# A change to a kernel

A Trainium2 kernel in Tile for eight cores. Each change is traced through the code before it is run; then its result is given, and at the end why.

## The inputs

From the reference program:

~~~python
kernel_name = 'mk_adaln_d1_jaxref_r4_b88a9c'
~~~

The reference program's inputs, by name, type and shape, before any split over the cores:

~~~text
L0_attn_x: bfloat16 [8, 512, 256]
L0_attn_in_proj_w: bfloat16 [1024, 256]
L0_attn_conv_w: bfloat16 [512, 4]
L0_attn_conv_b: bfloat16 [512]
L0_attn_x_proj_w: bfloat16 [48, 512]
L0_attn_dt_proj_w: bfloat16 [512, 16]
L0_attn_dt_proj_b: bfloat16 [512]
L0_attn_A_log: bfloat16 [512, 16]
L0_attn_D: bfloat16 [512]
L0_attn_out_proj_w: bfloat16 [256, 512]
L0_attn_ln1_w: bfloat16 [256]
L0_attn_ln1_b: bfloat16 [256]
L0_attn_ffn_w1: bfloat16 [512, 256]
L0_attn_ffn_b1: bfloat16 [512]
L0_attn_ffn_w2: bfloat16 [256, 512]
L0_attn_ffn_b2: bfloat16 [256]
L0_attn_ln2_w: bfloat16 [256]
L0_attn_ln2_b: bfloat16 [256]
L0_ffn_gate_w: bfloat16 [256, 8]
L0_ffn_gate_b: bfloat16 [8]
L0_ffn_w1: bfloat16 [8, 256, 1024]
L0_ffn_b1: bfloat16 [8, 1024]
L0_ffn_w2: bfloat16 [8, 1024, 256]
L0_ffn_b2: bfloat16 [8, 256]
L0_c: bfloat16 [8, 256]
L0_wmod: bfloat16 [256, 1536]
~~~

## The kernel

This version passes the check below. Parts that the changes do not touch are left out, as marked.

~~~python
from contextlib import ExitStack
import concourse.tile as tile
from concourse import bass, mybir
AF = mybir.ActivationFunctionType
ALU = mybir.AluOpType
F32 = mybir.dt.float32
BF = mybir.dt.bfloat16
I32 = mybir.dt.int32
ET = mybir.EngineType
P = 128
L = 512
DM = 256
DI = 512
DS = 16
NE = 8
FF = 1024
CH = [(0, 256), (256, 256)]
STEP = 512
HC = 256
def input_shard_spec():
    ax = ("core_a", "core_b", "hbm")
    return {"L0_attn_x": (ax, None, None), "L0_c": (ax, None)}
def kernel(tc, ins, outs):
# ... lines 24 to 31 left out
    act, vec, pool, pe, sp = nc.scalar, nc.vector, nc.gpsimd, nc.tensor, nc.sync
    def rows(ap):
        return ap.rearrange("(r f) -> r f", f=P)
    with tc.sbuf_pool(name="const", bufs=1) as cp, \
         tc.tile_pool(name="dram", bufs=1, space=bass.MemoryType.DRAM) as dp, \
# ... lines 37 to 43 left out
        def pre(shape=(P, 512), dt=F32):
            return ppps.tile(list(shape), dt, name="pre", tag="pre")
        x_sb = [cp.tile([P, 2, DM], BF, name=f"x_sb{i}") for i in range(2)]
        cT = pp.tile([P, 2], BF, name="cT")
        wmA = pp.tile([P, 2, 512], BF, name="wmA")
        inw = pp.tile([P, 4, DM], BF, name="inw")
        inz = pp.tile([P, 4, DM], BF, name="inz")
        convw = pp.tile([P, 16], BF, name="convw")
        vecA = pp.tile([8, P], BF, name="vecA")
        vecB = pp.tile([12, P], BF, name="vecB")
        xpw = pp.tile([48, DI], BF, name="xpw")
        dtw = pp.tile([P, 4, DS], BF, name="dtw")
        alog = pp.tile([P, 4, DS], BF, name="alog")
        gatew = cp.tile([P, 2, NE], BF, name="gatew")
        gateb = cp.tile([P, NE], BF, name="gateb")
        fb2 = cp.tile([P, DM], BF, name="fb2")
        fb2r = cp.tile([1, DM], BF, name="fb2r")
        b1s = cp.tile([P, FF], BF, name="b1s")
        b2s = cp.tile([P, DM], BF, name="b2s")
        w1 = cp.tile([P, NE, 2, FF], BF, name="w1")
        w2 = cp.tile([P, NE, 8, DM], BF, name="w2")
        ident = cp.tile([P, P], BF, name="ident")
        e0 = cp.tile([P, P], BF, name="e0")
        ones = cp.tile([P, P], BF, name="ones")
        upper = cp.tile([P, P], BF, name="upper")
        iota1 = cp.tile([P, P], BF, name="iota1")
        sel = cp.tile([P, NE, P], BF, name="sel")
        maskT = cp.tile([P, P], BF, name="maskT")
        heT = [cp.tile([P, 8, P], BF, name=f"heT{i}") for i in range(2)]
        hg = [cp.tile([P, 2, P], BF, name=f"hg{i}") for i in range(2)]
        dA = [cp.tile([P, STEP], F32, name=f"dA{i}") for i in range(6)]
        nhalf = pp.tile([P, 2], F32, name="nhalf")
        st0 = pp.tile([P, 4, 6], F32, name="st0")
        mv0 = pp.tile([P, 4, 2], F32, name="mv0")
        rs0 = pp.tile([P, 2, 2], F32, name="rs0")
        xh = pp.tile([P, 4, DM], BF, name="xh")
        vTA = cp.tile([P, 8], F32, name="vTA")
        vTB = cp.tile([P, 12], F32, name="vTB")
        b30 = cp.tile([P, 4], F32, name="b30")
        c30 = cp.tile([P, 1], F32, name="c30")
        ci = cp.tile([1, 4], I32, name="ci")
        yTs = [cp.tile([P, 2, P], BF, name=f"yTs{i}") for i in range(2)]
        eps = cp.tile([P, 2], F32, name="eps")
        b99 = cp.tile([P, 4], F32, name="b99")
        b1c = cp.tile([P, 4], BF, name="b1c")
        sc_bf = cp.tile([P, 2], BF, name="sc_bf")
        modA = pp.tile([P, 4], F32, name="modA")
        hT = [cp.tile([P, L], BF, name=f"hT{k}") for k in range(2)]
        dconv = pp.tile([P, 16, P], BF, name="dconv")
        WxT = pp.tile([P, 2, DI], BF, name="WxT")
        WzT = pp.tile([P, 2, DI], BF, name="WzT")
        xpT = pp.tile([P, 4, 48], BF, name="xpT")
        dtT = cp.tile([DS, DI], BF, name="dtT")
        xr = [pp.tile([P, L + 4], BF, name=f"xr{b}") for b in range(4)]
        xsT = [cp.tile([P, 4, HC], BF, name=f"xsT{c}") for c in range(2)]
        xdT = [cp.tile([48, HC], BF, name=f"xdT{c}") for c in range(2)]
        ygT = [cp.tile([P, L], BF, name=f"ygT{b}") for b in range(4)]
        cdram = dp.tile([DS, L], BF, name="cdram")
        CB = cp.tile([P, 2, DS, HC], BF, name="CB", tag="CB")
        Btok = [cp.tile([P, 2, DS], F32, name=f"Btok{c}") for c in range(2)]
        diagB = [[cp.tile([P, 8, P], BF, name=f"diagB{s}{h}") for h in range(2)] for s in range(4)]
        A = cp.tile([P, 4, DS], F32, name="A")
        dt = [[cp.tile([P, HC], F32, name=f"dt{c}{b}") for b in range(4)] for c in range(2)]
        uT = [[cp.tile([P, 2, P], BF, name=f"uT{c}{b}") for b in range(4)] for c in range(2)]
        diagD = cp.tile([P, 4, P], BF, name="diagD")
        outT = cp.tile([P, 4, DM], BF, name="outT")
        w1T = cp.tile([P, 2, DI], BF, name="w1T")
        w2T = cp.tile([P, 4, DM], BF, name="w2T")
        RT = cp.tile([P, 2, DM], BF, name="RT")
        G = cp.tile([P, DM], F32, name="G")
        gbr = cp.tile([P, DM], F32, name="gbr")
        cb1 = cp.tile([P, DM], F32, name="cb1")
        sbr = cp.tile([P, DM], F32, name="sbr")
        xB = cp.tile([P, 4, DM], F32, name="xB")
        hl = [cp.tile([P, DS], F32, name=f"hl{b}") for b in range(4)]
        outst = cp.tile([P, 4, DM], BF, name="outst")
        VB = {"D": 0, "ln1_w": 4, "ln1_b": 6, "ffn_b1": 8}
        def vcol(nm, i):
            if nm in VB:
                return vTB[:, VB[nm] + i:VB[nm] + i + 1]
            j = {"conv_b": 0, "dt_proj_b": 4}[nm] + i
            return vTA[:, j:j + 1]
        def cs(c):
            return slice(c * HC, (c + 1) * HC)
# ... lines 128 to 148 left out
        for b in range(4):
            pool.memset(xr[b][:, 0:3], 0.0)
        for tl in (gateb, fb2, b1s, b2s, e0, sel, maskT):
            vec.memset(tl[:], 0.0)
        for i in range(6):
            vec.memset(dA[i][:].rearrange("p (a t) -> p a t", t=P)[:, :, 0:1], 0.0)
# ... lines 155 to 161 left out
        def warmup(n):
            for _ in range(n):
                pe.matmul(out=warm[:], lhsT=ident[:], rhs=ident[:].unsqueeze(1).to_broadcast([P, 4, P]),
                          start=True, stop=True)
# ... lines 166 to 191 left out
        def trw(dst, src_, k, eng):
            pw = pre((P, DI), BF)
            for b in range(4):
                pe.transpose(out=pw[:, b * P:(b + 1) * P], in_=src_[:, b, k * P:(k + 1) * P], identity=ident[:])
            (eng.copy if eng is act else eng.tensor_copy)(out=dst[:, k, :], in_=pw[:])
        trw(WxT, inw, 0, act)
        trw(WxT, inw, 1, act)
        def mk_hT(c):
            pt = [pre((P, HC), BF) for _ in range(2)]
            for s in range(2):
                for k in range(2):
                    pe.transpose(out=pt[k][:, s * P:(s + 1) * P], in_=xh[:, 2 * c + s, k * P:(k + 1) * P], identity=ident[:])
            vec.tensor_scalar(out=hT[0][:, cs(c)], in0=pt[0][:], scalar1=modA[:, 0:1], scalar2=modA[:, 2:3],
                              op0=ALU.mult, op1=ALU.add)
            act.activation(out=hT[1][:, cs(c)], in_=pt[1][:], func=AF.Identity, scale=modA[:, 1:2], bias=modA[:, 3:4])
        def in_x(c):
            for b in range(4):
                px = pre((P, HC))
                for k in range(2):
                    pe.matmul(out=px[:], lhsT=WxT[:, k, b * P:(b + 1) * P], rhs=hT[k][:, cs(c)],
                              start=(k == 0), stop=(k == 1))
                if b % 2:
                    act.copy(out=xr[b][:, 3 + c * HC:3 + (c + 1) * HC], in_=px[:])
                else:
                    vec.tensor_copy(out=xr[b][:, 3 + c * HC:3 + (c + 1) * HC], in_=px[:])
        def conv(c):
            for b in range(4):
                px = pre((P, HC))
                for t in range(4):
                    pe.matmul(out=px[:], lhsT=dconv[:, 4 * b + t, :], rhs=xr[b][:, c * HC + t:(c + 1) * HC + t],
                              start=(t == 0), stop=(t == 3))
                act.activation(out=xsT[c][:, b, :], in_=px[:], func=AF.Silu, bias=vcol("conv_b", b))
# ... lines 224 to 238 left out
        def mk_diagB(s, h):
            pool.affine_select(out=diagB[s][h][:],
                               in_=Btok[s // 2][:, s % 2, 8 * h:8 * h + 8].unsqueeze(2).to_broadcast([P, 8, P]),
                               compare_op=ALU.is_equal, fill=0.0, base=0, pattern=[[0, 8], [-1, P]],
                               channel_multiplier=1)
# ... lines 244 to 249 left out
        vec.tensor_copy(out=vTA[:], in_=pvA[:])
# ... lines 251 to 255 left out
        vec.tensor_copy(out=xpT[:], in_=pxp[:])
# ... lines 257 to 269 left out
        vec.tensor_scalar(out=b30[:], in0=vTA[:, 4:8], scalar1=-1.0, scalar2=30.0, op0=ALU.mult, op1=ALU.add)
# ... lines 271 to 273 left out
        vec.tensor_copy(out=dtT[:], in_=pdt[:])
        act.activation(out=A[:], in_=alog[:], func=AF.Exp)
        vec.tensor_scalar(out=A[:], in0=A[:], scalar1=-1.0, scalar2=None, op0=ALU.mult)
        def dt_path(alloc, wk, c, b, fast=False):
            pd = alloc((P, HC))
            pe.matmul(out=pd[:], lhsT=dtT[:, b * P:(b + 1) * P], rhs=xdT[c][0:DS, :], start=True, stop=True)
            m = wk.tile([P, HC], F32, name="spm", bufs=1)
            act.activation(out=m[:], in_=pd[:], func=AF.Relu, scale=-1.0, bias=b30[:, b:b + 1])
            act.activation(out=m[:], in_=m[:], func=AF.Exp, scale=-1.0, bias=c30[:, 0:1])
            act.activation(out=m[:], in_=m[:], func=AF.Ln, bias=1.0)
            yield
            vec.scalar_tensor_tensor(out=dt[c][b][:], in0=pd[:], scalar=vcol("dt_proj_b", b), in1=m[:],
                                     op0=ALU.add, op1=ALU.max)
            yield
            u = wk.tile([P, HC], BF, name="u", bufs=1)
            (vec if fast else pool).tensor_tensor(out=u[:], in0=dt[c][b][:], in1=xsT[c][:, b, :], op=ALU.mult)
            yield
            pu = alloc((P, HC), BF)
            for s in range(2):
                pe.transpose(out=pu[:, s * P:(s + 1) * P], in_=u[:, s * P:(s + 1) * P], identity=ident[:])
            act.copy(out=uT[c][b][:], in_=pu[:].rearrange("p (s d) -> p s d", s=2))
            yield
        for _ in dt_path(pre, pp, 0, 0, fast=True):
# ... lines 297 to 301 left out
        vec.tensor_copy(out=vTB[:], in_=pvB[:])
# ... lines 303 to 306 left out
        prep.__exit__(None, None, None)
        pbig = stack.enter_context(tc.psum_pool(name="big", bufs=3, reuse_waits="tile"))
        py = stack.enter_context(tc.psum_pool(name="py", bufs=1, reuse_waits="tile"))
        pps = stack.enter_context(tc.psum_pool(name="ps", bufs=3, reuse_waits="tile"))
        sc = stack.enter_context(tc.sbuf_pool(name="scan", bufs=4, reuse_waits="tile"))
        tail = [0]
        def ps(shape=(P, 512), dt=F32):
            if tail[0]:
                tail[0] += 1
                if tail[0] % 2:
                    return pbig.tile(list(shape), dt, name="big", tag="big")
            return pps.tile(list(shape), dt, name="ps", tag="ps")
        latep = tc.sbuf_pool(name="late", bufs=1, reuse_waits="tile")
        lp = latep.__enter__()
        outw = lp.tile([P, 2, DI], BF, name="outw")
        fw1 = lp.tile([P, 4, DM], BF, name="fw1")
        fw2 = lp.tile([P, 2, DI], BF, name="fw2")
        wmG = lp.tile([P, 2, 4, DM], BF, name="wmG")
        ln2bc = lp.tile([P, 2, DM], BF, name="ln2bc")
        gab = lp.tile([P, 2, DM], F32, name="gab")
        sg = lp.tile([P, 2, DM], F32, name="sg")
# ... lines 328 to 398 left out
        steps = []
        for c, (t0, T) in enumerate(CH):
            ng = STEP // T
            for b in range(4):
                for q in range(DS // ng):
                    steps.append((c, b, q))
        N = len(steps)
        hs, hcs, pbs, yps, cgs = {}, {}, {}, {}, {}
        def dAv(i):
            T = CH[steps[i][0]][1]
            return dA[i % 6][:].rearrange("p (a t) -> p a t", t=T)
        def exps(i):
            if i >= N:
                return
            c, b, q = steps[i]
            t0, T = CH[c]
            ng = STEP // T
            lo = t0 % HC
            v = dAv(i)
            for j in range(ng):
                n = ng * q + j
                act.activation(out=v[:, j, 1:T], in_=dt[t0 // HC][b][:, lo + 1:lo + T], func=AF.Exp, scale=A[:, b, n:n + 1])
        def dbx(i):
            if i >= N:
                return
            c, b, q = steps[i]
            t0, T = CH[c]
            ng = STEP // T
            sb = T // P
            if c and b == 0 and q == 0:
                d0 = sc.tile([P, 4, DS], F32, name="d0", bufs=1)
                for bb in range(4):
                    pool.tensor_tensor(out=d0[:, bb, :], in0=A[:, bb, :],
                                       in1=dt[t0 // HC][bb][:, t0 % HC:t0 % HC + 1].to_broadcast([P, DS]), op=ALU.mult)
                act.activation(out=d0[:], in_=d0[:], func=AF.Exp)
                cgs[c] = d0
            if c and q == 0:
                cg = sc.tile([P, DS], BF, name="cg", bufs=2)
                pool.tensor_tensor(out=cg[:], in0=cgs[c][:, b, :], in1=hl[b][:], op=ALU.mult)
                cgs[c, b] = cg
            pb_ = pbig.tile([P, ng, T], F32, name="big", tag="big")
            n0 = ng * q
            for s2 in range(sb):
                s = t0 // P + s2
                pe.matmul(out=pb_[:, :, s2 * P:(s2 + 1) * P], lhsT=uT[s // 2][b][:, s % 2, :],
                          rhs=diagB[s][n0 // 8][:, n0 % 8:n0 % 8 + ng, :],
                          start=(s2 == 0), stop=(s2 == sb - 1 and not c))
            if c:
                pe.matmul(out=pb_[:, :, 0], lhsT=ident[:], rhs=cgs[c, b][:, n0:n0 + ng], start=False, stop=True)
            pbs[i] = pb_
        def scan(i):
            c, b, q = steps[i]
            T = CH[c][1]
            h = sc.tile([P, STEP // T, T], BF, name="h")
            vec.tensor_tensor_scan(out=h[:].rearrange("p a t -> p (a t)"), data0=dA[i % 6][:],
                                   data1=pbs.pop(i)[:].rearrange("p a t -> p (a t)"),
                                   initial=0.0, op0=ALU.mult, op1=ALU.add)
            hs[i] = h
        def hmul(i):
            if i < 0 or i >= N:
                return
            c, b, q = steps[i]
            t0, T = CH[c]
            ng = STEP // T
            h = hs.pop(i)
            if c + 1 < len(CH):
                act.copy(out=hl[b][:, ng * q:ng * q + ng], in_=h[:, :, T - 1])
            hc = sc.tile([P, ng, T], BF, name="hc")
            (vec if i % 6 == 5 else pool).tensor_tensor(out=hc[:], in0=h[:], in1=CB[:, t0 // HC, ng * q:ng * q + ng, t0 % HC:t0 % HC + T], op=ALU.mult)
            hcs[i] = hc
        def ysum(i):
            if i < 0 or i >= N:
                return
            c, b, q = steps[i]
            t0, T = CH[c]
            ng = STEP // T
            if q == 0:
                yps[b] = py.tile([P, T], F32, name="yp")
                pe.matmul(out=yps[b][:], lhsT=diagD[:, b, :], rhs=xsT[t0 // HC][:, b, t0 % HC:t0 % HC + T], start=True, stop=False)
            hc = hcs.pop(i)
            last = q == DS // ng - 1
            for j in range(ng):
                pe.matmul(out=yps[b][:], lhsT=ident[:], rhs=hc[:, j, :], start=False, stop=(last and j == ng - 1))
            return last
        def yg(i):
            c, b, q = steps[i]
            t0, T = CH[c]
            vec.tensor_tensor(out=ygT[b][:, t0:t0 + T], in0=yps[b][:], in1=ygT[b][:, t0:t0 + T], op=ALU.mult)
        def rstd(mv, k, sb):
            r_ = wp.tile([P, 2], F32, name="rstd")
            act.activation(out=r_[:, 0:sb], in_=mv[:, 0:sb, 1], func=AF.Ln, bias=eps[:, k:k + 1])
            act.activation(out=r_[:, 0:sb], in_=r_[:, 0:sb], func=AF.Exp, scale=-0.5)
            return r_
        def stats(src_, sb):
            st = wp.tile([P, 2, 6], F32, name="st")
            mv = wp.tile([P, 2, 2], F32, name="mv")
            for s2 in range(sb):
                vec.bn_stats(out=st[:, s2, :], in_=src_[:, s2, :])
            for s2 in range(sb):
                vec.bn_aggr(out=mv[:, s2, :], in_=st[:, s2, :])
            return mv
        units = {}
        def post(c):
# ... lines 502 to 504 left out
            for s2 in range(sb):
# ... lines 506 to 509 left out
                for b in range(4):
                    pe.matmul(out=pa[:, s2, :], lhsT=ygT[b][:, ts:ts + P], rhs=outT[:, b, :], start=False, stop=(b == 3))
            mv = stats(pa, sb)
            yield
            r_ = rstd(mv, 0, sb)
            xh1 = wp.tile([P, sb, DM], BF, name="xh1")
            for s2 in range(sb):
                vec.tensor_scalar(out=xh1[:, s2, :], in0=pa[:, s2, :], scalar1=mv[:, s2, 0:1], scalar2=r_[:, s2:s2 + 1],
                                  op0=ALU.subtract, op1=ALU.mult)
            yield
            h1T = wp.tile([P, 2, T], BF, name="h1T")
            pt = ps((P, 2, T), BF)
            for k in range(2):
                for s2 in range(sb):
                    pe.transpose(out=pt[:, k, s2 * P:(s2 + 1) * P], in_=xh1[:, s2, k * P:(k + 1) * P], identity=ident[:])
            for k in range(2):
                act.activation(out=h1T[:, k, :], in_=pt[:, k, :], func=AF.Identity, scale=vcol("ln1_w", k),
                               bias=vcol("ln1_b", k))
            yield
            fT = wp.tile([P, 4, T], BF, name="fT")
            for f2 in range(2):
                pf = ps((P, 2, T))
                for f in range(2):
                    fb = 2 * f2 + f
                    for k in range(2):
                        pe.matmul(out=pf[:, f, :], lhsT=w1T[:, k, fb * P:(fb + 1) * P], rhs=h1T[:, k, :],
                                  start=(k == 0), stop=(k == 1))
                for f in range(2):
                    fb = 2 * f2 + f
                    act.activation(out=fT[:, fb, :], in_=pf[:, f, :], func=AF.Relu, scale=0.99, bias=b99[:, fb:fb + 1])
                yield
            pf2 = ps((P, sb, DM))
            for s2 in range(sb):
                sl = slice(s2 * P, (s2 + 1) * P)
                pe.matmul(out=pf2[:, s2, :], lhsT=e0[:], rhs=fb2[:], start=True, stop=False)
                for k in range(2):
                    pe.matmul(out=pf2[:, s2, k * P:(k + 1) * P], lhsT=h1T[:, k, sl], rhs=ident[:], start=False, stop=False)
                    pe.matmul(out=pf2[:, s2, :], lhsT=h1T[:, k, sl], rhs=RT[:, k, :], start=False, stop=False)
                for fb in range(4):
                    pe.matmul(out=pf2[:, s2, :], lhsT=fT[:, fb, sl], rhs=w2T[:, fb, :], start=False, stop=(fb == 3))
            mv = stats(pf2, sb)
            x1 = wp.tile([P, sb, DM], F32, name="x1")
            for s2 in range(sb):
                vec.scalar_tensor_tensor(out=x1[:, s2, :], in0=pf2[:, s2, :], scalar=mv[:, s2, 0:1], in1=G[:],
                                         op0=ALU.subtract, op1=ALU.mult)
            yield
            r_ = rstd(mv, 0, sb)
            for s2 in range(sb):
                vec.scalar_tensor_tensor(out=x1[:, s2, :], in0=x1[:, s2, :], scalar=r_[:, s2:s2 + 1],
                                         in1=xB[:, t0 // P + s2, :], op0=ALU.mult, op1=ALU.add)
            mv = stats(x1, sb)
            h3f = wp.tile([P, sb, DM], F32, name="h3f")
            for s2 in range(sb):
                vec.scalar_tensor_tensor(out=h3f[:, s2, :], in0=x1[:, s2, :], scalar=mv[:, s2, 0:1], in1=cb1[:],
                                         op0=ALU.subtract, op1=ALU.mult)
            yield
            r_ = rstd(mv, 1, sb)
            h3 = wp.tile([P, sb, DM], BF, name="h3")
            for s2 in range(sb):
                vec.scalar_tensor_tensor(out=h3[:, s2, :], in0=h3f[:, s2, :], scalar=r_[:, s2:s2 + 1], in1=sbr[:],
                                         op0=ALU.mult, op1=ALU.add)
            units[c] = (x1, h3)
            yield
        def moe(c, s2, un):
            t0, T = CH[c]
            x1, h3 = units[c]
            h3T = wp.tile([P, 2, P], BF, name="h3T")
            pt = ps((P, 2, P), BF)
            for k in range(2):
                pe.transpose(out=pt[:, k, :], in_=h3[:, s2, k * P:(k + 1) * P], identity=ident[:])
# ... lines 580 to 582 left out
            for k in range(2):
                pe.matmul(out=pl[:], lhsT=h3T[:, k, :], rhs=gatew[:, k, :], start=(k == 0), stop=False)
            pe.matmul(out=pl[:], lhsT=e0[:], rhs=gateb[:], start=False, stop=True)
            m8 = wp.tile([P, 8], F32, name="m8")
            vec.max(out=m8[:], in_=pl[:])
            mask = wp.tile([P, NE], BF, name="mask")
            vec.tensor_scalar(out=mask[:], in0=pl[:], scalar1=m8[:, 1:2], scalar2=None, op0=ALU.is_ge)
            yield
            pc = ps((P, 2, NE))
            pe.matmul(out=pc[:, 0, :], lhsT=upper[:], rhs=mask[:], start=True, stop=True)
            pe.matmul(out=pc[:, 1, :], lhsT=ones[:], rhs=mask[:], start=True, stop=True)
            pmt = ps((NE, P), BF)
            pe.transpose(out=pmt[:], in_=mask[:], identity=ident[:])
            cnt = wp.tile([1, NE], I32, name="cnt")
            vec.tensor_scalar(out=cnt[:], in0=pc[0:1, 1, :], scalar1=1.0, scalar2=None, op0=ALU.max)
            posm = wp.tile([P, NE], BF, name="posm")
            vec.tensor_tensor(out=posm[:], in0=pc[:, 0, :], in1=mask[:], op=ALU.mult)
            S = wp.tile([P, NE, P], BF, name="S")
            vec.tensor_tensor(out=S[:], in0=iota1[:].unsqueeze(1).to_broadcast([P, NE, P]),
                              in1=posm[:].unsqueeze(2).to_broadcast([P, NE, P]), op=ALU.is_equal)
            vec.tensor_copy(out=maskT[0:NE, :], in_=pmt[:])
            yield
            c1_, c128, c4, c2_ = cregs
            _, ne = nc.values_load_multi_w_load_instructions(
# ... lines 607 to 609 left out
            for e in (0, 4):
                pe.move_shape([pe.shape_register(e + i) for i in range(4)],
                              [((c1_, ne[e + i]), unit, unit, unit) for i in range(4)])
                act.move_shape([act.shape_register(e + i) for i in range(4)],
                               [((c1_, ne[e + i]), (c128, c4), unit, unit) for i in range(4)])
                act.move_shape([act.shape_register(8 + e + i) for i in range(4)],
                               [((c1_, ne[e + i]), (c128, c2_), unit, unit) for i in range(4)])
            ST = wp.tile([P, NE, P], BF, name="ST")
            pst = ps((P, NE, P), BF)
            for e in range(NE):
                pe.transpose(out=pst[:, e, :], in_=S[:, e, :], identity=ident[:])
            act.copy(out=ST[:], in_=pst[:])
            yield
            acc = py.tile([P, DM], F32, name="acc")
            pe.matmul(out=acc[:], lhsT=maskT[:], rhs=b2s[:], start=True, stop=False)
            yts = {}
            for e in range(NE + 4):
                if e < NE:
                    pr, ar2 = pe.shape_register(e), act.shape_register(8 + e)
                    pg = ps((P, 2, P))
                    for k in range(2):
                        pe.matmul(out=pg[:, k, :].shape_from_register(pr), lhsT=h3[:, s2, k * P:(k + 1) * P],
                                  rhs=S[:, e, :].shape_from_register(pr), start=True, stop=True)
                    act.activation(out=hg[e % 2][:].shape_from_register(ar2), in_=pg[:].shape_from_register(ar2), func=AF.Copy)
                if 0 <= e - 1 < NE:
                    e1 = e - 1
                    pr, ar = pe.shape_register(e1), act.shape_register(e1)
                    for f2 in range(2):
                        pf = ps((P, 4, P))
                        for f in range(4):
# ... lines 640 to 642 left out
                            for k in range(2):
                                pe.matmul(out=pf[:, f, :].shape_from_register(pr), lhsT=w1[:, e1, k, fb * P:(fb + 1) * P],
                                          rhs=hg[e1 % 2][:, k, :].shape_from_register(pr), start=False, stop=(k == 1))
                        act.activation(out=heT[e1 % 2][:, 4 * f2:4 * f2 + 4, :].shape_from_register(ar),
                                       in_=pf[:].shape_from_register(ar), func=AF.Relu)
                if 0 <= e - 2 < NE:
                    e2 = e - 2
                    pr, ar2 = pe.shape_register(e2), act.shape_register(8 + e2)
                    po = ps((P, 2, P))
                    for dh in range(2):
                        for fb in range(8):
                            pe.matmul(out=po[:, dh, :].shape_from_register(pr), lhsT=w2[:, e2, fb, dh * P:(dh + 1) * P],
                                      rhs=heT[e2 % 2][:, fb, :].shape_from_register(pr), start=(fb == 0), stop=(fb == 7))
                    act.activation(out=yTs[e2 % 2][:].shape_from_register(ar2), in_=po[:].shape_from_register(ar2), func=AF.Copy)
                if 0 <= e - 3 < NE:
                    e3 = e - 3
                    pk = ps((P, 2, P), BF)
                    for dh in range(2):
                        pe.transpose(out=pk[:, dh, :], in_=yTs[e3 % 2][:, dh, :], identity=ident[:])
                    yt = wp.tile([P, DM], BF, name="yt", bufs=2)
                    vec.tensor_copy(out=yt[:], in_=pk[:].rearrange("p a b -> p (a b)"))
                    yts[e3] = yt
                if e >= 4:
                    pe.matmul(out=acc[:], lhsT=ST[:, e - 4, :], rhs=yts.pop(e - 4)[:], start=False, stop=(e == NE + 3))
                yield
            fo = wp.tile([P, DM], F32, name="fo")
            vec.tensor_tensor(out=fo[:], in0=acc[:], in1=gbr[:], op=ALU.mult)
            vec.tensor_tensor(out=outst[:, t0 // P + s2, :], in0=fo[:], in1=x1[:, s2, :], op=ALU.add)
            yield
        wp = None
        cregs = None
        def load_cregs():
            _, v = nc.values_load_multi_w_load_instructions(
                ci[0:1, :], engines=[ET.PE, ET.Activation], min_val=1, max_val=P,
                skip_runtime_bounds_check_because="constants 1, 128, 4 and 2 written by this kernel")
            return v
        def bg0():
            for b in range(1, 4):
                yield from dt_path(ps, sc, 0, b)
            for b in range(4):
                yield from dt_path(ps, sc, 1, b)
        def bg1():
            for _ in range(12):
                yield
            for s in range(2, 4):
                for h in range(2):
                    mk_diagB(s, h)
                    yield
            yield from late_prep()
        def bg_chunk(c):
            yield from post(c)
            for s2 in range(CH[c][1] // P):
                yield from moe(c, s2, 0)
        def weave(lo, hi, *bgs):
            for i in range(lo, hi):
                exps(i + 4)
                dbx(i + 2)
                hmul(i - 1)
                last = ysum(i - 2)
                scan(i)
                if last:
                    yg(i - 2)
                for bg in bgs:
                    next(bg, None)
        def drain():
            hmul(N - 1)
            if ysum(N - 2):
                yg(N - 2)
            if ysum(N - 1):
                yg(N - 1)
        n0 = sum(1 for s in steps if s[0] == 0)
        for i in range(4):
# ... lines 715 to 717 left out
        b0 = bg0()
        b1 = bg1()
        weave(0, n0 + 2, b0, b1)
        for _ in b1:
            pass
        latep.__exit__(None, None, None)
        wp = stack.enter_context(tc.sbuf_pool(name="work", bufs=1, reuse_waits="tile"))
        cregs = load_cregs()
        for t_ in heT + hg + yTs:
            vec.memset(t_[:], 0.0)
        b1 = bg_chunk(0)
        weave(n0 + 2, N, b1)
        drain()
        tail[0] = 1
        for _ in b1:
            pass
        for _ in bg_chunk(1):
            pass
        order.__exit__(None, None, None)
        every = cp.tile([P, 8, 4 * DM], BF, name="every", tag="CB")
        with tc.collective(replica_groups=[list(range(8))], shared_outs=[every[:]], sems=1) as cc:
# ... lines 739 to 745 left out
~~~

## The check

Each version is built for the chip and then run in the instruction-level simulator with its race detector on. The run must end, and the outputs must be finite and agree with the reference within bounds. A version can fail by a data race, a semaphore race, a deadlock, NaN or inf, wrong values, a read of memory that it has not written, or a refusal by the build. The simulator fills memory that was never written with NaN and refuses most reads of bytes that still belong to an earlier tile. Tile gives a tile its slot at its first write; tiles of one tag take their slots in the order in which the code first writes them, while other ready work may be reordered; a deadlock over slots is found when the kernel is built. The race detector takes semaphore waits and drains, with what follows from them, as order. Queue order serves between TensorE's matmuls and transposes, except in the row-tile case below; on another engine it does not order a compute instruction's write after an earlier compute instruction's read, whatever the distance. It also counts as data races, when nothing orders them, two engines on one PSUM bank and 32-partition quadrant, reads included; two matmuls from different row tiles of one tiling mode into one bank and quadrant; and two Pool instructions in which different Q7 cores both read or both write the same 16 partitions, the cores being counted from each operand's start partition. A wait on an engine's compute instruction covers its earlier compute instructions. Most reads of SBUF or PSUM bytes last written under another tensor's name are refused, padding included.

## Change 1, to the kernel above

~~~diff
--- before.py
+++ after.py
@@ -14,7 +14,7 @@
 DS = 16
 NE = 8
 FF = 1024
-CH = [(0, 256), (256, 256)]
+CH = [(0, 256), (256, 128), (384, 128)]
 STEP = 512
 HC = 256
 def input_shard_spec():
@@ -68,9 +68,9 @@
         upper = cp.tile([P, P], BF, name="upper")
         iota1 = cp.tile([P, P], BF, name="iota1")
         sel = cp.tile([P, NE, P], BF, name="sel")
-        maskT = cp.tile([P, P], BF, name="maskT")
-        heT = [cp.tile([P, 8, P], BF, name=f"heT{i}") for i in range(2)]
-        hg = [cp.tile([P, 2, P], BF, name=f"hg{i}") for i in range(2)]
+        maskT = [cp.tile([P, P], BF, name=f"maskT{i}") for i in range(2)]
+        heT = [cp.tile([P, 8, P], BF, name=f"heT{i}") for i in range(4)]
+        hg = [cp.tile([P, 2, P], BF, name=f"hg{i}") for i in range(4)]
         dA = [cp.tile([P, STEP], F32, name=f"dA{i}") for i in range(6)]
         nhalf = pp.tile([P, 2], F32, name="nhalf")
         st0 = pp.tile([P, 4, 6], F32, name="st0")
@@ -82,7 +82,8 @@
         b30 = cp.tile([P, 4], F32, name="b30")
         c30 = cp.tile([P, 1], F32, name="c30")
         ci = cp.tile([1, 4], I32, name="ci")
-        yTs = [cp.tile([P, 2, P], BF, name=f"yTs{i}") for i in range(2)]
+        yTs = [cp.tile([P, 2, P], BF, name=f"yTs{i}") for i in range(4)]
+        zer = cp.tile([P, P], BF, name="zer")
         eps = cp.tile([P, 2], F32, name="eps")
         b99 = cp.tile([P, 4], F32, name="b99")
         b1c = cp.tile([P, 4], BF, name="b1c")
@@ -148,7 +149,7 @@
         pool.memset(nhalf[:], -0.5)
         for b in range(4):
             pool.memset(xr[b][:, 0:3], 0.0)
-        for tl in (gateb, fb2, b1s, b2s, e0, sel, maskT):
+        for tl in (gateb, fb2, b1s, b2s, e0, sel, zer, maskT[0], maskT[1]):
             vec.memset(tl[:], 0.0)
         for i in range(6):
             vec.memset(dA[i][:].rearrange("p (a t) -> p a t", t=P)[:, :, 0:1], 0.0)
@@ -277,10 +278,11 @@
         def dt_path(alloc, wk, c, b, fast=False):
             pd = alloc((P, HC))
             pe.matmul(out=pd[:], lhsT=dtT[:, b * P:(b + 1) * P], rhs=xdT[c][0:DS, :], start=True, stop=True)
-            m = wk.tile([P, HC], F32, name="spm", bufs=1)
+            m = wk.tile([P, HC], F32, name="spm", bufs=2)
             act.activation(out=m[:], in_=pd[:], func=AF.Relu, scale=-1.0, bias=b30[:, b:b + 1])
             act.activation(out=m[:], in_=m[:], func=AF.Exp, scale=-1.0, bias=c30[:, 0:1])
             act.activation(out=m[:], in_=m[:], func=AF.Ln, bias=1.0)
+            yield
             yield
             vec.scalar_tensor_tensor(out=dt[c][b][:], in0=pd[:], scalar=vcol("dt_proj_b", b), in1=m[:],
                                      op0=ALU.add, op1=ALU.max)
@@ -308,7 +310,7 @@
         pbig = stack.enter_context(tc.psum_pool(name="big", bufs=3, reuse_waits="tile"))
         py = stack.enter_context(tc.psum_pool(name="py", bufs=1, reuse_waits="tile"))
         pps = stack.enter_context(tc.psum_pool(name="ps", bufs=3, reuse_waits="tile"))
-        sc = stack.enter_context(tc.sbuf_pool(name="scan", bufs=4, reuse_waits="tile"))
+        sc = stack.enter_context(tc.sbuf_pool(name="scan", bufs=5, reuse_waits="tile"))
         tail = [0]
         def ps(shape=(P, 512), dt=F32):
             if tail[0]:
@@ -403,6 +405,7 @@
                 for q in range(DS // ng):
                     steps.append((c, b, q))
         N = len(steps)
+        n0 = sum(1 for s in steps if s[0] == 0)
         hs, hcs, pbs, yps, cgs = {}, {}, {}, {}, {}
         def dAv(i):
             T = CH[steps[i][0]][1]
@@ -415,6 +418,8 @@
             ng = STEP // T
             lo = t0 % HC
             v = dAv(i)
+            if T == P and i < n0 + 6:
+                pool.memset(dA[i % 6][:].rearrange("p (a t) -> p a t", t=HC)[:, :, P:P + 1], 0.0)
             for j in range(ng):
                 n = ng * q + j
                 act.activation(out=v[:, j, 1:T], in_=dt[t0 // HC][b][:, lo + 1:lo + T], func=AF.Exp, scale=A[:, b, n:n + 1])
@@ -436,7 +441,7 @@
                 cg = sc.tile([P, DS], BF, name="cg", bufs=2)
                 pool.tensor_tensor(out=cg[:], in0=cgs[c][:, b, :], in1=hl[b][:], op=ALU.mult)
                 cgs[c, b] = cg
-            pb_ = pbig.tile([P, ng, T], F32, name="big", tag="big")
+            pb_ = pbig.tile([P, STEP], F32, name="big", tag="big")[:].rearrange("p (a t) -> p a t", t=T)
             n0 = ng * q
             for s2 in range(sb):
                 s = t0 // P + s2
@@ -449,9 +454,9 @@
         def scan(i):
             c, b, q = steps[i]
             T = CH[c][1]
-            h = sc.tile([P, STEP // T, T], BF, name="h")
-            vec.tensor_tensor_scan(out=h[:].rearrange("p a t -> p (a t)"), data0=dA[i % 6][:],
-                                   data1=pbs.pop(i)[:].rearrange("p a t -> p (a t)"),
+            h = sc.tile([P, STEP], BF, name="h")[:].rearrange("p (a t) -> p a t", t=T)
+            vec.tensor_tensor_scan(out=h.rearrange("p a t -> p (a t)"), data0=dA[i % 6][:],
+                                   data1=pbs.pop(i).rearrange("p a t -> p (a t)"),
                                    initial=0.0, op0=ALU.mult, op1=ALU.add)
             hs[i] = h
         def hmul(i):
@@ -463,8 +468,8 @@
             h = hs.pop(i)
             if c + 1 < len(CH):
                 act.copy(out=hl[b][:, ng * q:ng * q + ng], in_=h[:, :, T - 1])
-            hc = sc.tile([P, ng, T], BF, name="hc")
-            (vec if i % 6 == 5 else pool).tensor_tensor(out=hc[:], in0=h[:], in1=CB[:, t0 // HC, ng * q:ng * q + ng, t0 % HC:t0 % HC + T], op=ALU.mult)
+            hc = sc.tile([P, STEP], BF, name="hc")[:].rearrange("p (a t) -> p a t", t=T)
+            (vec if (i % 4 == 3 if c == 0 else i % 6 == 5) else pool).tensor_tensor(out=hc, in0=h, in1=CB[:, t0 // HC, ng * q:ng * q + ng, t0 % HC:t0 % HC + T], op=ALU.mult)
             hcs[i] = hc
         def ysum(i):
             if i < 0 or i >= N:
@@ -473,17 +478,17 @@
             t0, T = CH[c]
             ng = STEP // T
             if q == 0:
-                yps[b] = py.tile([P, T], F32, name="yp")
-                pe.matmul(out=yps[b][:], lhsT=diagD[:, b, :], rhs=xsT[t0 // HC][:, b, t0 % HC:t0 % HC + T], start=True, stop=False)
+                yps[b] = py.tile([P, HC], F32, name="yp")[:, 0:T]
+                pe.matmul(out=yps[b], lhsT=diagD[:, b, :], rhs=xsT[t0 // HC][:, b, t0 % HC:t0 % HC + T], start=True, stop=False)
             hc = hcs.pop(i)
             last = q == DS // ng - 1
             for j in range(ng):
-                pe.matmul(out=yps[b][:], lhsT=ident[:], rhs=hc[:, j, :], start=False, stop=(last and j == ng - 1))
+                pe.matmul(out=yps[b], lhsT=ident[:], rhs=hc[:, j, :], start=False, stop=(last and j == ng - 1))
             return last
         def yg(i):
             c, b, q = steps[i]
             t0, T = CH[c]
-            vec.tensor_tensor(out=ygT[b][:, t0:t0 + T], in0=yps[b][:], in1=ygT[b][:, t0:t0 + T], op=ALU.mult)
+            vec.tensor_tensor(out=ygT[b][:, t0:t0 + T], in0=yps[b], in1=ygT[b][:, t0:t0 + T], op=ALU.mult)
         def rstd(mv, k, sb):
             r_ = wp.tile([P, 2], F32, name="rstd")
             act.activation(out=r_[:, 0:sb], in_=mv[:, 0:sb, 1], func=AF.Ln, bias=eps[:, k:k + 1])
@@ -509,35 +514,37 @@
                               start=(k == 0), stop=False)
                 for b in range(4):
                     pe.matmul(out=pa[:, s2, :], lhsT=ygT[b][:, ts:ts + P], rhs=outT[:, b, :], start=False, stop=(b == 3))
+            yield
             mv = stats(pa, sb)
             yield
             r_ = rstd(mv, 0, sb)
-            xh1 = wp.tile([P, sb, DM], BF, name="xh1")
+            yield
+            xh1 = wp.tile([P, 2, DM], BF, name="xh1", tag="tmpB")
             for s2 in range(sb):
                 vec.tensor_scalar(out=xh1[:, s2, :], in0=pa[:, s2, :], scalar1=mv[:, s2, 0:1], scalar2=r_[:, s2:s2 + 1],
                                   op0=ALU.subtract, op1=ALU.mult)
             yield
-            h1T = wp.tile([P, 2, T], BF, name="h1T")
+            h1T = wp.tile([P, 2, HC], BF, name="h1T", tag="tmpB")
             pt = ps((P, 2, T), BF)
             for k in range(2):
                 for s2 in range(sb):
                     pe.transpose(out=pt[:, k, s2 * P:(s2 + 1) * P], in_=xh1[:, s2, k * P:(k + 1) * P], identity=ident[:])
             for k in range(2):
-                act.activation(out=h1T[:, k, :], in_=pt[:, k, :], func=AF.Identity, scale=vcol("ln1_w", k),
+                act.activation(out=h1T[:, k, 0:T], in_=pt[:, k, :], func=AF.Identity, scale=vcol("ln1_w", k),
                                bias=vcol("ln1_b", k))
             yield
-            fT = wp.tile([P, 4, T], BF, name="fT")
+            fT = wp.tile([P, 4, HC], BF, name="fT", tag="tmpA")
             for f2 in range(2):
                 pf = ps((P, 2, T))
                 for f in range(2):
                     fb = 2 * f2 + f
                     for k in range(2):
-                        pe.matmul(out=pf[:, f, :], lhsT=w1T[:, k, fb * P:(fb + 1) * P], rhs=h1T[:, k, :],
+                        pe.matmul(out=pf[:, f, :], lhsT=w1T[:, k, fb * P:(fb + 1) * P], rhs=h1T[:, k, 0:T],
                                   start=(k == 0), stop=(k == 1))
                 for f in range(2):
                     fb = 2 * f2 + f
-                    act.activation(out=fT[:, fb, :], in_=pf[:, f, :], func=AF.Relu, scale=0.99, bias=b99[:, fb:fb + 1])
-                yield
+                    act.activation(out=fT[:, fb, 0:T], in_=pf[:, f, :], func=AF.Relu, scale=0.99, bias=b99[:, fb:fb + 1])
+            yield
             pf2 = ps((P, sb, DM))
             for s2 in range(sb):
                 sl = slice(s2 * P, (s2 + 1) * P)
@@ -547,33 +554,34 @@
                     pe.matmul(out=pf2[:, s2, :], lhsT=h1T[:, k, sl], rhs=RT[:, k, :], start=False, stop=False)
                 for fb in range(4):
                     pe.matmul(out=pf2[:, s2, :], lhsT=fT[:, fb, sl], rhs=w2T[:, fb, :], start=False, stop=(fb == 3))
+            yield
             mv = stats(pf2, sb)
-            x1 = wp.tile([P, sb, DM], F32, name="x1")
+            x1 = wp.tile([P, 2, DM], F32, name="x1", bufs=2)
+            r_ = rstd(mv, 0, sb)
             for s2 in range(sb):
                 vec.scalar_tensor_tensor(out=x1[:, s2, :], in0=pf2[:, s2, :], scalar=mv[:, s2, 0:1], in1=G[:],
                                          op0=ALU.subtract, op1=ALU.mult)
             yield
-            r_ = rstd(mv, 0, sb)
             for s2 in range(sb):
                 vec.scalar_tensor_tensor(out=x1[:, s2, :], in0=x1[:, s2, :], scalar=r_[:, s2:s2 + 1],
                                          in1=xB[:, t0 // P + s2, :], op0=ALU.mult, op1=ALU.add)
             mv = stats(x1, sb)
-            h3f = wp.tile([P, sb, DM], F32, name="h3f")
+            r_ = rstd(mv, 1, sb)
+            h3f = wp.tile([P, 2, DM], F32, name="h3f", tag="tmpA")
             for s2 in range(sb):
                 vec.scalar_tensor_tensor(out=h3f[:, s2, :], in0=x1[:, s2, :], scalar=mv[:, s2, 0:1], in1=cb1[:],
                                          op0=ALU.subtract, op1=ALU.mult)
             yield
-            r_ = rstd(mv, 1, sb)
-            h3 = wp.tile([P, sb, DM], BF, name="h3")
+            h3 = wp.tile([P, 2, DM], BF, name="h3", bufs=2)
             for s2 in range(sb):
                 vec.scalar_tensor_tensor(out=h3[:, s2, :], in0=h3f[:, s2, :], scalar=r_[:, s2:s2 + 1], in1=sbr[:],
                                          op0=ALU.mult, op1=ALU.add)
-            units[c] = (x1, h3)
+            units[c] = [x1, h3, None]
             yield
         def moe(c, s2, un):
             t0, T = CH[c]
-            x1, h3 = units[c]
-            h3T = wp.tile([P, 2, P], BF, name="h3T")
+            x1, h3, _ = units[c]
+            h3T = wp.tile([P, 2, P], BF, name=f"h3T{un}")
             pt = ps((P, 2, P), BF)
             for k in range(2):
                 pe.transpose(out=pt[:, k, :], in_=h3[:, s2, k * P:(k + 1) * P], identity=ident[:])
@@ -583,9 +591,10 @@
             for k in range(2):
                 pe.matmul(out=pl[:], lhsT=h3T[:, k, :], rhs=gatew[:, k, :], start=(k == 0), stop=False)
             pe.matmul(out=pl[:], lhsT=e0[:], rhs=gateb[:], start=False, stop=True)
-            m8 = wp.tile([P, 8], F32, name="m8")
+            yield
+            m8 = wp.tile([P, 8], F32, name=f"m8{un}")
             vec.max(out=m8[:], in_=pl[:])
-            mask = wp.tile([P, NE], BF, name="mask")
+            mask = wp.tile([P, NE], BF, name=f"mask{un}")
             vec.tensor_scalar(out=mask[:], in0=pl[:], scalar1=m8[:, 1:2], scalar2=None, op0=ALU.is_ge)
             yield
             pc = ps((P, 2, NE))
@@ -593,14 +602,15 @@
             pe.matmul(out=pc[:, 1, :], lhsT=ones[:], rhs=mask[:], start=True, stop=True)
             pmt = ps((NE, P), BF)
             pe.transpose(out=pmt[:], in_=mask[:], identity=ident[:])
-            cnt = wp.tile([1, NE], I32, name="cnt")
+            yield
+            cnt = wp.tile([1, NE], I32, name=f"cnt{un}")
             vec.tensor_scalar(out=cnt[:], in0=pc[0:1, 1, :], scalar1=1.0, scalar2=None, op0=ALU.max)
-            posm = wp.tile([P, NE], BF, name="posm")
+            posm = wp.tile([P, NE], BF, name=f"posm{un}")
             vec.tensor_tensor(out=posm[:], in0=pc[:, 0, :], in1=mask[:], op=ALU.mult)
-            S = wp.tile([P, NE, P], BF, name="S")
+            S = wp.tile([P, NE, P], BF, name=f"S{un}")
             vec.tensor_tensor(out=S[:], in0=iota1[:].unsqueeze(1).to_broadcast([P, NE, P]),
                               in1=posm[:].unsqueeze(2).to_broadcast([P, NE, P]), op=ALU.is_equal)
-            vec.tensor_copy(out=maskT[0:NE, :], in_=pmt[:])
+            vec.tensor_copy(out=maskT[un][0:NE, :], in_=pmt[:])
             yield
             c1_, c128, c4, c2_ = cregs
             _, ne = nc.values_load_multi_w_load_instructions(
@@ -608,32 +618,37 @@
                 skip_runtime_bounds_check_because="counts of 128 tokens, clamped from below to 1")
             unit = (c1_, c1_)
             for e in (0, 4):
-                pe.move_shape([pe.shape_register(e + i) for i in range(4)],
+                pe.move_shape([pe.shape_register(8 * un + e + i) for i in range(4)],
                               [((c1_, ne[e + i]), unit, unit, unit) for i in range(4)])
-                act.move_shape([act.shape_register(e + i) for i in range(4)],
+                act.move_shape([act.shape_register(8 * un + e + i) for i in range(4)],
                                [((c1_, ne[e + i]), (c128, c4), unit, unit) for i in range(4)])
-                act.move_shape([act.shape_register(8 + e + i) for i in range(4)],
+                act.move_shape([act.shape_register(16 + 8 * un + e + i) for i in range(4)],
                                [((c1_, ne[e + i]), (c128, c2_), unit, unit) for i in range(4)])
-            ST = wp.tile([P, NE, P], BF, name="ST")
+            ST = wp.tile([P, NE, P], BF, name=f"ST{un}")
             pst = ps((P, NE, P), BF)
             for e in range(NE):
                 pe.transpose(out=pst[:, e, :], in_=S[:, e, :], identity=ident[:])
             act.copy(out=ST[:], in_=pst[:])
             yield
-            acc = py.tile([P, DM], F32, name="acc")
-            pe.matmul(out=acc[:], lhsT=maskT[:], rhs=b2s[:], start=True, stop=False)
-            yts = {}
-            for e in range(NE + 4):
+            if units[c][2] is None:
+                at = py.tile([P, 2, DM], F32, name="acc")
+                sb = T // P
+                pe.matmul(out=at[:, 0:sb, :].rearrange("p a d -> p (a d)"), lhsT=zer[:], rhs=b1s[:, 0:sb * DM], start=True, stop=False)
+                units[c][2] = at
+            acc = units[c][2][:, s2, :]
+            pe.matmul(out=acc, lhsT=maskT[un][:], rhs=b2s[:], start=False, stop=False)
+            yts, pks = {}, {}
+            for e in range(NE + 5):
                 if e < NE:
-                    pr, ar2 = pe.shape_register(e), act.shape_register(8 + e)
+                    pr, ar2 = pe.shape_register(8 * un + e), act.shape_register(16 + 8 * un + e)
                     pg = ps((P, 2, P))
                     for k in range(2):
                         pe.matmul(out=pg[:, k, :].shape_from_register(pr), lhsT=h3[:, s2, k * P:(k + 1) * P],
                                   rhs=S[:, e, :].shape_from_register(pr), start=True, stop=True)
-                    act.activation(out=hg[e % 2][:].shape_from_register(ar2), in_=pg[:].shape_from_register(ar2), func=AF.Copy)
+                    act.activation(out=hg[2 * un + e % 2][:].shape_from_register(ar2), in_=pg[:].shape_from_register(ar2), func=AF.Copy)
                 if 0 <= e - 1 < NE:
                     e1 = e - 1
-                    pr, ar = pe.shape_register(e1), act.shape_register(e1)
+                    pr, ar = pe.shape_register(8 * un + e1), act.shape_register(8 * un + e1)
                     for f2 in range(2):
                         pf = ps((P, 4, P))
                         for f in range(4):
@@ -642,32 +657,37 @@
                                       rhs=sel[:, e1, :].shape_from_register(pr), start=True, stop=False)
                             for k in range(2):
                                 pe.matmul(out=pf[:, f, :].shape_from_register(pr), lhsT=w1[:, e1, k, fb * P:(fb + 1) * P],
-                                          rhs=hg[e1 % 2][:, k, :].shape_from_register(pr), start=False, stop=(k == 1))
-                        act.activation(out=heT[e1 % 2][:, 4 * f2:4 * f2 + 4, :].shape_from_register(ar),
+                                          rhs=hg[2 * un + e1 % 2][:, k, :].shape_from_register(pr), start=False, stop=(k == 1))
+                        act.activation(out=heT[2 * un + e1 % 2][:, 4 * f2:4 * f2 + 4, :].shape_from_register(ar),
                                        in_=pf[:].shape_from_register(ar), func=AF.Relu)
                 if 0 <= e - 2 < NE:
                     e2 = e - 2
-                    pr, ar2 = pe.shape_register(e2), act.shape_register(8 + e2)
+                    pr, ar2 = pe.shape_register(8 * un + e2), act.shape_register(16 + 8 * un + e2)
                     po = ps((P, 2, P))
                     for dh in range(2):
                         for fb in range(8):
                             pe.matmul(out=po[:, dh, :].shape_from_register(pr), lhsT=w2[:, e2, fb, dh * P:(dh + 1) * P],
-                                      rhs=heT[e2 % 2][:, fb, :].shape_from_register(pr), start=(fb == 0), stop=(fb == 7))
-                    act.activation(out=yTs[e2 % 2][:].shape_from_register(ar2), in_=po[:].shape_from_register(ar2), func=AF.Copy)
+                                      rhs=heT[2 * un + e2 % 2][:, fb, :].shape_from_register(pr), start=(fb == 0), stop=(fb == 7))
+                    act.activation(out=yTs[2 * un + e2 % 2][:].shape_from_register(ar2), in_=po[:].shape_from_register(ar2), func=AF.Copy)
                 if 0 <= e - 3 < NE:
                     e3 = e - 3
                     pk = ps((P, 2, P), BF)
                     for dh in range(2):
-                        pe.transpose(out=pk[:, dh, :], in_=yTs[e3 % 2][:, dh, :], identity=ident[:])
-                    yt = wp.tile([P, DM], BF, name="yt", bufs=2)
-                    vec.tensor_copy(out=yt[:], in_=pk[:].rearrange("p a b -> p (a b)"))
-                    yts[e3] = yt
-                if e >= 4:
-                    pe.matmul(out=acc[:], lhsT=ST[:, e - 4, :], rhs=yts.pop(e - 4)[:], start=False, stop=(e == NE + 3))
+                        pe.transpose(out=pk[:, dh, :], in_=yTs[2 * un + e3 % 2][:, dh, :], identity=ident[:])
+                    pks[e3] = pk
+                if 0 <= e - 4 < NE:
+                    yt = wp.tile([P, DM], BF, name=f"yt{un}", bufs=2)
+                    vec.tensor_copy(out=yt[:], in_=pks.pop(e - 4)[:].rearrange("p a b -> p (a b)"))
+                    yts[e - 4] = yt
+                if e >= 5:
+                    pe.matmul(out=acc, lhsT=ST[:, e - 5, :], rhs=yts.pop(e - 5)[:], start=False, stop=(e == NE + 4 and s2 == T // P - 1))
                 yield
-            fo = wp.tile([P, DM], F32, name="fo")
-            vec.tensor_tensor(out=fo[:], in0=acc[:], in1=gbr[:], op=ALU.mult)
-            vec.tensor_tensor(out=outst[:, t0 // P + s2, :], in0=fo[:], in1=x1[:, s2, :], op=ALU.add)
+            if s2 < T // P - 1:
+                return
+            for s in range(T // P):
+                fo = wp.tile([P, DM], F32, name="fo")
+                vec.tensor_tensor(out=fo[:], in0=units[c][2][:, s, :], in1=gbr[:], op=ALU.mult)
+                vec.tensor_tensor(out=outst[:, t0 // P + s, :], in0=fo[:], in1=x1[:, s, :], op=ALU.add)
             yield
         wp = None
         cregs = None
@@ -677,10 +697,15 @@
                 skip_runtime_bounds_check_because="constants 1, 128, 4 and 2 written by this kernel")
             return v
         def bg0():
-            for b in range(1, 4):
-                yield from dt_path(ps, sc, 0, b)
-            for b in range(4):
-                yield from dt_path(ps, sc, 1, b)
+            todo = [(0, b) for b in range(1, 4)] + [(1, b) for b in range(4)]
+            live = []
+            k = 0
+            while todo or live:
+                if todo and k % 3 == 0:
+                    live.append(dt_path(ps, sc, *todo.pop(0)))
+                live = [p for p in live if next(p, 0) is None]
+                k += 1
+                yield
         def bg1():
             for _ in range(12):
                 yield
@@ -689,35 +714,37 @@
                     mk_diagB(s, h)
                     yield
             yield from late_prep()
-        def bg_chunk(c):
+        def bg_post(c, after=None):
             yield from post(c)
-            for s2 in range(CH[c][1] // P):
-                yield from moe(c, s2, 0)
+        def bg_moe(c, s2, un):
+            while c not in units:
+                yield
+            yield from moe(c, s2, un)
         def weave(lo, hi, *bgs):
             for i in range(lo, hi):
                 exps(i + 4)
                 dbx(i + 2)
                 hmul(i - 1)
-                last = ysum(i - 2)
+                last = ysum(i - 3)
                 scan(i)
                 if last:
-                    yg(i - 2)
+                    yg(i - 3)
                 for bg in bgs:
                     next(bg, None)
         def drain():
             hmul(N - 1)
-            if ysum(N - 2):
-                yg(N - 2)
+            for i in (N - 3, N - 2):
+                if ysum(i):
+                    yg(i)
             if ysum(N - 1):
                 yg(N - 1)
-        n0 = sum(1 for s in steps if s[0] == 0)
         for i in range(4):
             exps(i)
         dbx(0)
         dbx(1)
         b0 = bg0()
         b1 = bg1()
-        weave(0, n0 + 2, b0, b1)
+        weave(0, n0 + 3, b0, b1)
         for _ in b1:
             pass
         latep.__exit__(None, None, None)
@@ -725,14 +752,19 @@
         cregs = load_cregs()
         for t_ in heT + hg + yTs:
             vec.memset(t_[:], 0.0)
-        b1 = bg_chunk(0)
-        weave(n0 + 2, N, b1)
+        strm = [bg_post(0), bg_moe(0, 0, 0), bg_moe(0, 1, 1)]
+        n1 = n0 + sum(1 for s in steps if s[0] == 1)
+        weave(n0 + 3, n1 + 3, *strm)
+        strm += [bg_post(1), bg_moe(1, 0, 0)]
+        weave(n1 + 3, N, *strm)
         drain()
         tail[0] = 1
-        for _ in b1:
-            pass
-        for _ in bg_chunk(1):
-            pass
+        strm += [bg_post(2), bg_moe(2, 0, 1)]
+        live = True
+        while live:
+            live = False
+            for s in strm:
+                live = next(s, 0) != 0 or live
         order.__exit__(None, None, None)
         every = cp.tile([P, 8, 4 * DM], BF, name="every", tag="CB")
         with tc.collective(replica_groups=[list(range(8))], shared_outs=[every[:]], sems=1) as cc:
~~~

### Trace

1. The diff in order.
 - `CH`: three chunks of 256, 128, 128 columns.
 - `maskT` becomes two tiles; `heT`, `hg`, `yTs` become four each; new `zer`. All sit in `cp`.
 - The early memset list takes `zer` and both `maskT`.
 - `dt_path`: `spm` gets bufs=2 and one more yield. `sc` gets bufs=5.
 - `n0` moves up; `exps` gains a Pool memset on `dA`.
 - `pb_`, `h`, `hc`, `yp` become fixed-size tiles with views.
 - `hmul` changes its engine choice; `ysum` lags by three.
 - `post`: more yields, tags `tmpA`/`tmpB`, `x1` and `h3` bufs=2, `units` holds a third entry.
 - `moe`: names, shape registers and buffers by `un`; one `acc` per chunk; `pk` is held one tick; `yt` is one tick later.
 - `bg0` runs staggered pipelines; the streams go in `strm`; drain covers N-3.

2. Steps: c=0 gives 4*8=32, c=1 and c=2 give 4*4=16 each, so N=64, n0=32, n1=48. Inside `dbx`, `n0 = ng * q` is a local, while `exps` reads the outer 32.

3. Does `dA` have zeros at 0, 128, 256, 384 when T=128? The first memset sets all four. The T=256 steps write `v[:, j, 1:T]`, which destroys 128 and 384. For i=32..37 (slots 2,3,4,5,0,1) the Pool memset writes exactly 128 and 384 on the t=HC view, and the later T=128 writes skip each column 0. All six slots are covered. Tile orders the memset after scan(i-6). Closed.

4. Carry between chunks. `d0` for c=2 reads `dt[1][bb][:, 128:129]`, and `lo`=128. `hl[b]` is now also written for c=1, as `c + 1 < len(CH)` is 1+1<3. The cg of step 44 is made at i=42 and the hl[3] overwrite by hmul(44) comes at i=45; hmul(47) is at i=48 and cg of step 60 at i=58. For c>0 `pb_` gets one start=True matmul over all 512 columns, then the ident matmul on column 0 with start=False. The bits are set, so it adds. Holds for c=1 and c=2.

5. `bg0`: launches at k=0,3,...,18; each path writes dt on its third call and uT on its fifth. Path b=1 has dt at i=2, and exps(8) is at i=4; uT at i=4, dbx(8) at i=6. The last has dt at k=20, uT at k=22, while exps(32) is at i=28. `live` keeps generators that yield None and drops the 0. Two paths are live, and spm has two slots. Closed.

6. Lag of three: yg(31) falls at i=34, the last trip of weave(0,35), so post(0) reads finished `ygT`. yg(47) falls at i=50, before post(1) at i=51. The last trip, i=63, does ysum(60); drain does hmul(63), ysum 61, 62, 63. Live hc tiles: three of five. `yp`: yg comes before the next q=0. Good.

7. Can two users of `un`=0 collide? post has ten yields: post(0) sets units[0] at i=44, post(1) at i=60, post(2) at tick 73. Printed `moe` lines give pl at +0, mask +1, pc +2, S +3, ST +4, e=0 at +5, e=12 at +17. So moe(0,0,0) ends its ST0 reads at 61 and its shape registers at e=9, tick 58. moe(1,0,0) writes S0 at 63, then registers and ST0 at 64. Lines 580-582 are left out; a yield there shifts both alike. moe(0,1,1) ends near 62, and moe(2,0,1) starts at 73. No overlap of registers, which Tile might not see as data.

8. `acc` with one slot: moe(1,0,0) reads it in `fo` at 60+18=78; moe(2,0,1) opens the next at 73+5=78. The older stream comes first in `strm`, so the release is emitted first. Closed on order.

9. The `acc` bank: the zero matmul with start=True covers both halves (512 fp32, one bank), then both units add with start=False. The Trainium skill's PSUM page says start clears bits over the whole bank; here it happens once and its write covers every later column, so write dependencies pin it first. `zer` is written by memset, and `b1s` is finite. Only the last half has stop; the skill says last_mm has no effect. For sb=1 only 256 columns are written and read.

10. Slots of tag `ps`, three. At the pc tick the code allocates pc0, pmt0, pc1, pmt1, four tiles before any release is emitted. Is that a cycle? pmt1 waits for a slot; pc0 is freed by cnt0 and posm0 on VectorE, which need mask0 only, and the VectorE work before them (scan, yg) uses PE work earlier than pmt1. No cycle.
 In the loop, pk of two streams plus pa of post(1) can fill three slots while pg waits. The pk copy needs yt, freed by an acc matmul of an earlier tick, and not pg. `pa` is freed by xh1, which needs no further ps tile. This leans on VectorE's ready work going ahead while TensorE waits, which Tile allows.

11. `tmpB`, one slot: h1T is first written by the activation from pt, whose transposes are the last reads of xh1. `tmpA`: h3f is written after the pf2 matmuls read fT. `x1` bufs=2: x1(2) near tick 71 needs x1(0), done at `fo` near 62. rstd and mv have one slot each, and each new one follows the last use. With sb=1 only written halves are read: `h1T[:, k, 0:T]`, `fT[:, fb, sl]`.

12. `heT + hg + yTs` memsets reach all four copies after `work` opens, so full-width transposes of yTs read own bytes. `maskT[un]` rows 8 and up are zero from the early memset.

13. PSUM: big 3, ps 3, yp 1, acc 1 make eight banks. SBUF in bytes from printed tiles: const 176584; sc 10240+2048+512+256+64=13120; work about 21888. Sum 211592, a few hundred more with padding, against about 208 KiB = 212992. It fits by about 1 KiB; with `late` (15360 printed) it is 205064. late_prep is partly left out, so any more there is not counted.

14. Shape registers: ACT reaches 16+8+7=31, PE 15. The Trainium skill does not say how many exist. The Pool memset is on SBUF, and hmul on VectorE or Pool reads SBUF only. Legal.

15. Forecast: no fault follows from the printed lines. The riskiest new access is the shared `acc` with two interleaved units, closed by the `zer` matmul with `start=True` issued once per chunk; after it come slot pressure on `ps`, the narrow SBUF sum and the register count. A pass is expected, with a build refusal or a slot deadlock as the leftover.

Verdict before the run: it passes the check (chance of passing: 72 in 100).

### Result

The version passed the check.

## Why change 1 passed

A near version read memory that it had not written, or went out of bounds:

~~~text
concourse.bass_interp.WorkerFailure: Worker process crashed during simulation: 1 (exit code 1), 2 (exit code 1), 3 (exit code 1), 4 (exit code 1), 5 (exit code 1), 6 (exit code 1), 7 (exit code 1), 8 (exit code 1)
Worker 1 raised RuntimeError: Attempt to read data for sbuf tensor dt13_208 (id: 106) accessed memory that's uninitialized
(The other workers' errors are in this exception's `raised`, and on stderr.)
~~~

From that version to this one:

~~~diff
--- before.py
+++ after.py
@@ -681,9 +681,12 @@
                     yts[e - 4] = yt
                 if e >= 5:
-                    pe.matmul(out=acc, lhsT=ST[:, e - 5, :], rhs=yts.pop(e - 5)[:], start=False, stop=(e == NE + 4))
+                    pe.matmul(out=acc, lhsT=ST[:, e - 5, :], rhs=yts.pop(e - 5)[:], start=False, stop=(e == NE + 4 and s2 == T // P - 1))
                 yield
-            fo = wp.tile([P, DM], F32, name=f"fo{un}")
-            vec.tensor_tensor(out=fo[:], in0=acc, in1=gbr[:], op=ALU.mult)
-            vec.tensor_tensor(out=outst[:, t0 // P + s2, :], in0=fo[:], in1=x1[:, s2, :], op=ALU.add)
+            if s2 < T // P - 1:
+                return
+            for s in range(T // P):
+                fo = wp.tile([P, DM], F32, name="fo")
+                vec.tensor_tensor(out=fo[:], in0=units[c][2][:, s, :], in1=gbr[:], op=ALU.mult)
+                vec.tensor_tensor(out=outst[:, t0 // P + s, :], in0=fo[:], in1=x1[:, s, :], op=ALU.add)
             yield
         wp = None
@@ -695,8 +698,13 @@
             return v
         def bg0():
-            for b in range(1, 4):
-                yield from dt_path(ps, sc, 0, b)
-            for b in range(4):
-                yield from dt_path(ps, sc, 1, b)
+            todo = [(0, b) for b in range(1, 4)] + [(1, b) for b in range(4)]
+            live = []
+            k = 0
+            while todo or live:
+                if todo and k % 3 == 0:
+                    live.append(dt_path(ps, sc, *todo.pop(0)))
+                live = [p for p in live if next(p, 0) is None]
+                k += 1
+                yield
         def bg1():
             for _ in range(12):
~~~

The place where it could break is the write of `dt[1][3]` against its first reader. That reader is `d0` in `dbx(32)`, called at i=30 before the background streams advance. It loops `for bb in range(4)`, so it reads `dt[1][bb]` for all four blocks, and every one must be written by tick 29.

The change gives `dt_path` five yields and moves the `dt` write to the third call. The near version already has this, but with the sequential `bg0`. Seven paths of five ticks put `dt13`, the seventh, at tick 5*6+2=32, while `dt12` lands at 27. Only `dt13` is late, which matches "sbuf tensor dt13_208 ... uninitialized". The message does not name the reading instruction; `d0` is the likely one, by this count.

The passing version launches a path `if todo and k % 3 == 0`. The seventh starts at k=18 and writes `dt13` at k=20, ten ticks before `d0`. Before the change, four yields per path put it at 4*6+1=25.

The deciding rule comes from the message and the stated check: most reads of unwritten memory are refused, and this one was. Tile orders accesses in traced order, so a write issued after its reader cannot feed it. The other hunk, on `fo`, does not touch `dt`.

On a chip. No chip run of this version is shown, and a pass in the simulator leaves that open.

The trace in hindsight. The forecast was right. Step 5 decided it: `dt` at k=20 precedes even the earlier `exps(32)` at i=28, so `d0` at i=30 is covered, though the step never names `d0`. Step 15 instead called the shared `acc` the riskiest access.

Step 13 is 120 bytes high in "work about 21888" from printed tiles: they add to 21768, so the sum is 211472, about 1,300 below about 212,800. The 21888 already rounds small tiles to 32 bytes. The other totals recount.

The pass settles, for the build and simulator, the doubts on `ps` slots, SBUF space and the shape-register count. Step 7's ticks rest on no yield in the left-out lines of `post` and `moe`; step 10 leans on VectorE's ready work going ahead while TensorE waits; step 13 on unseen `late_prep` lines.

To carry over. When a yield is added to a generator that fills buffers in the background, recount the tick of the last buffer's write against the first reader of any of them, including a loop that reads all blocks at once.
